# A change to a kernel

A Trainium2 kernel in raw Bass. Each change is traced through the code before it is run; then its result is given, and at the end why.

## The inputs

From the reference program:

~~~python
kernel_name = 'mk_macaron_d2_jaxref_r8_55f65a'
~~~

The reference program's inputs, by name, type and shape:

~~~text
L0_attn_x: float32 [8, 256, 128]
L0_attn_W_q: float32 [128, 1024]
L0_attn_W_k: float32 [128, 1024]
L0_attn_W_v: float32 [128, 1024]
L0_attn_W_o: float32 [1024, 128]
L0_ffn_Wr: float32 [128, 8]
L0_ffn_norm_w: float32 [8, 128]
L0_ffn_Wg: float32 [8, 128, 256]
L0_ffn_Wu: float32 [8, 128, 256]
L0_ffn_Wd: float32 [8, 256, 128]
L0_ffn_f_norm: float32 [128]
L0_ffn_fWg: float32 [128, 64]
L0_ffn_fWu: float32 [128, 64]
L0_ffn_fWd: float32 [64, 128]
L1_attn_W_q: float32 [128, 128]
L1_attn_W_k: float32 [128, 128]
L1_attn_W_v: float32 [128, 128]
L1_attn_W_o: float32 [128, 128]
L1_ffn_gate_w: float32 [128, 8]
L1_ffn_gate_b: float32 [8]
L1_ffn_sh_w1: float32 [128, 512]
L1_ffn_sh_b1: float32 [512]
L1_ffn_sh_w2: float32 [512, 128]
L1_ffn_sh_b2: float32 [128]
L1_ffn_ew1: float32 [8, 128, 512]
L1_ffn_eb1: float32 [8, 512]
L1_ffn_ew2: float32 [8, 512, 128]
L1_ffn_eb2: float32 [8, 128]
~~~

## The kernel

This version passes the check below. Parts that the changes do not touch are left out, as marked.

~~~python
from contextlib import ExitStack
import concourse.bass as bass
from concourse import mybir
F32 = mybir.dt.float32
F32R = mybir.dt.float32r
BF16 = mybir.dt.bfloat16
ALU = mybir.AluOpType
ACT = mybir.ActivationFunctionType
AX = mybir.AxisListType
P = 128
NB, T = 8, 256
NT = NB * T // P
TOK = NB * T
W512 = 512
NC = TOK // W512
NE = 8
SEQ = NE + 1
CAP = 512
NM = 4
MISC = 8
LN_EPS = 1e-5
RMS_EPS = 1e-6
def layer_norm(nc, g, sb, sem, mixture, split=True):
    x, xr, PS = g["x"], g["xr"], g["PS"]
# ... lines 25 to 37 left out
    def pool_part(pool):
        pool.memset(eps_ln[:], LN_EPS).then_inc(s_eps, 1)
        pool.memset(eps_rms[:], RMS_EPS).then_inc(s_eps, 1)
    def act_part(act):
# ... lines 42 to 48 left out
        for k in range(NC):
            cols = slice(k * W512, (k + 1) * W512)
            act.wait_ge(s_tr, k + 1)
            act.activation(g["xT"][:, cols], PS[:, k, :], ACT.Copy).then_inc(s_xT, 1)
            if split:
                act.activation(g["xhi"][:, cols], PS[:, k, :], ACT.Copy).then_inc(s_xT, 1)
    def dve_part(dve):
        n = [0]
        def then(ins):
            n[0] += 1
            ins.then_inc(s_ln, 1)
            dve.wait_ge(s_ln, n[0])
# ... lines 61 to 64 left out
        dve.tensor_tensor(m2[:], st[:, :, 2], st[:, :, 5], ALU.add)
        then(dve.tensor_tensor(diff[:], st[:, :, 1], st[:, :, 4], ALU.subtract))
        then(dve.tensor_tensor(diff[:], diff[:], diff[:], ALU.mult))
        then(dve.scalar_tensor_tensor(out=m2[:], in0=diff[:], scalar=P / 4.0, in1=m2[:],
# ... lines 69 to 81 left out
        def low(k):
            cols = slice(k * W512, (k + 1) * W512)
            dve.wait_ge(s_xT, 2 * (k + 1))
            dve.tensor_tensor(g["xlo"][:, cols], g["xT"][:, cols], g["xhi"][:, cols].bitcast(F32),
                              ALU.subtract).then_inc(s_xlo, 1)
        for t in range(NT):
            dve.tensor_scalar(xr[:, t, :], x[:, t, :], mean[:, t:t + 1], row_scale[:, t:t + 1],
                              ALU.subtract, ALU.mult).then_inc(s_xr, 1)
            if split and t % 4 == 3 and t > 8:
                low(t // 4 - 2)
# ... lines 92 to 94 left out
    def pe_part(pe):
        for t in range(NT):
            pe.wait_ge(s_xr, t + 1)
            ins = pe.transpose(PS[:, t // 4, (t % 4) * P:(t % 4 + 1) * P], xr[:, t, :], g["ident"][:])
            if t % 4 == 3:
                ins.then_inc(s_tr, 1)
    return pool_part, act_part, dve_part, pe_part, rms, s_xT, s_xlo
def mixture_block(nc, g, tag, kind, weights):
    x, xr, PS = g["x"], g["xr"], g["PS"]
    A = kind == "A"
    NF = 2 if A else 4
    NF0 = 1 if A else 4
    QF = 2 if A else 1
    UP = NM * P
    WC = UP + NF * P + MISC
    LAST = SEQ - 1
    with ExitStack() as c:
        def sb(name, shape, dt=F32):
            return c.enter_context(nc.sbuf_tensor(f"{tag}_{name}", shape, dt))
        def sem(name):
            return g["sem"](f"{tag}_{name}")
# ... lines 116 to 129 left out
        wrow = [sb(f"wrow{i}", [P, TOK]) for i in range(3)]
        gate = [sb(f"gate{i}", [P, NF, W512]) for i in range(2)] if A else None
        hid = [sb(f"hid{i}", [P, NF, W512]) for i in range(2)]
        hhi = [sb(f"hhi{i}", [P, NF, W512], F32R) for i in range(2)]
        hlo = [sb(f"hlo{i}", [P, NF, W512], F32R) for i in range(2)]
        part = [sb(f"part{i}", [P, W512]) for i in range(2)]
        acc = sb("acc", [P, TOK])
        kept = sb("kept", [P, TOK])
# ... lines 138 to 165 left out
        SPLIT = 6 if A else 5
        n_first, n_second = (1, 2) if A else (2, 1)
        block = c.enter_context(nc.Block())
        def banks(n):
            return QF * feats(n)
        def feats(n):
            return 0 if isinstance(n, int) and n == 0 else NC * NF0 + (n - 1) * (NC * NF)
        def low(engine, n, k):
            first = isinstance(n, int) and n == 0
            nf = NF0 if first else NF
            if not (first and k < 2):
                engine.wait_ge(s_down, 4 * n + k - 1)
            for m in range(nf):
                engine.wait_ge(s_hhi if A else s_gelu, feats(n) + nf * k + m + 1)
                engine.tensor_tensor(hlo[k % 2][:, m, :], hid[k % 2][:, m, :], hhi[k % 2][:, m, :].bitcast(F32),
                                     ALU.subtract).then_inc(s_lo, 1)
        @block.sync
        def _(sp):
            def load(n, i):
                sp.dma_start(raw[i][:], weights[bass.ds(n, 1)].rearrange("a p c -> (a p) c")).then_inc(s_raw[i], 16)
            load(0, 0)
            load(1, 1)
            with sp.Fori(2, LAST, 2) as n:
                sp.wait_ge(s_down, 4 * n - 4)
                load(n, 0)
                sp.wait_ge(s_down, 4 * n)
                load(n + 1, 1)
            sp.wait_ge(s_down, 4 * LAST - 4)
            load(LAST, 0)
        @block.gpsimd
        def _(pool):
            one = g["ones"][:, 0:1]
            def split(n, i, reused):
                at = n * SPLIT
                pool.wait_ge(s_raw[i], 8 * n + (16 if i == 0 else 8))
                if reused:
# ... lines 202 to 214 left out
                pool.tensor_tensor(dnhi[i][:], dn, one.to_broadcast([P, NF * P]), ALU.mult).then_inc(s_split, 1)
                pool.wait_ge(s_split, at + SPLIT - 2)
                pool.tensor_tensor(uplo[i][:], src, uphi[i][:].bitcast(F32), ALU.subtract).then_inc(s_split, 1)
                pool.tensor_tensor(dnlo[i][:], dn, dnhi[i][:].bitcast(F32), ALU.subtract).then_inc(s_split, 1)
                if A:
                    pool.wait_ge(s_split, at + SPLIT - 1)
            def weigh_acc(k, cols):
                pool.wait_ge(s_part, 4 + k + 1)
                pool.wait_ge(s_rowc, k + 1)
                pool.tensor_tensor(acc[:, cols], acc[:, cols], wrow[1][:, cols], ALU.mult).then_inc(s_comb, 1)
            def add_kept(k, cols):
                pool.wait_ge(s_part, 4 + k + 1)
                pool.wait_ge(s_rowc, (8 if A else 0) + k + 1)
                pool.tensor_tensor(kept[:, cols], kept[:, cols], wrow[2 if A else 1][:, cols],
                                   ALU.mult).then_inc(s_comb, 1)
                if A:
                    pool.wait_ge(s_comb, 4 + 2 * k + 1)
                    pool.wait_ge(s_acc, 4 + k)
                else:
                    pool.wait_ge(s_comb, 2 * k + 1)
                pool.tensor_tensor(acc[:, cols], acc[:, cols], kept[:, cols], ALU.add).then_inc(s_comb, 1)
            def add_bias(k, cols):
                pool.wait_ge(s_rowc, 8 + k + 1)
                pool.wait_ge(s_acc, 4 + k)
                pool.tensor_tensor(acc[:, cols], acc[:, cols], wrow[2][:, cols], ALU.add).then_inc(s_comb, 1)
            def add_rows(k, cols):
                tiles = slice(4 * k, 4 * k + 4)
                by = (g["fscale"][:, tiles].unsqueeze(2) if A else half[:].unsqueeze(2)).to_broadcast([P, 4, P])
                pool.tensor_tensor(xr[:, tiles, :], xr[:, tiles, :], by, ALU.mult).then_inc(s_skip, 1)
                pool.wait_ge(s_skip, 2 * k + 1)
                pool.tensor_tensor(x[:, tiles, :], x[:, tiles, :], xr[:, tiles, :], ALU.add).then_inc(s_skip, 1)
            first_extra, second_extra = (weigh_acc, add_kept) if A else (add_kept, add_bias)
            def add(n, extra=None, count=0):
                for k in range(NC):
                    cols = slice(k * W512, (k + 1) * W512)
                    if extra:
                        extra(k, cols)
                    pool.wait_ge(s_part, 4 * n + k + 1)
                    if count:
                        pool.wait_ge(s_comb, (0 if n == 2 else 4 * n_first) + count * (k + 1))
                    if not (isinstance(n, int) and n == 2 and k == 0):
                        pool.wait_ge(s_acc, 4 * n - 8 + k)
                    pool.tensor_tensor(acc[:, cols], acc[:, cols], part[k % 2][:], ALU.add).then_inc(s_acc, 1)
# ... lines 258 to 278 left out
        def _(pe):
            def group(k):
                return slice(k * W512, (k + 1) * W512)
            def up(n, i, k):
                nf = NF0 if isinstance(n, int) and n == 0 else NF
# ... lines 284 to 301 left out
            def down(n, i, k):
                first = isinstance(n, int) and n == 0
                nf = NF0 if first else NF
                pe.wait_ge(s_lo, feats(n) + nf * (k + 1))
                if not (first and k < 2):
                    pe.wait_ge(s_part, 4 * n + k - 1)
                for f in range(nf):
                    w, bank = slice(f * P, (f + 1) * P), PS[:, k % 2, :]
                    pe.matmul(bank, dnhi[i][:, w], hhi[k % 2][:, f, :], start=f == 0, stop=False)
                    pe.matmul(bank, dnlo[i][:, w], hhi[k % 2][:, f, :], start=False, stop=False)
                    ins = pe.matmul(bank, dnhi[i][:, w], hlo[k % 2][:, f, :], start=False, stop=f == nf - 1)
                ins.then_inc(s_down, 1)
            def rows(at, which, reuse):
                for k in range(NC):
                    if reuse or k >= 2:
                        pe.wait_ge(s_rowc, at + k - 1)
                    pe.matmul(PS[:, 2 + k % 2, :], which[:], g["wT"][:, group(k)], start=True, stop=True).then_inc(s_row, 1)
            def one_pass(n, i):
                up(n, i, 0)
                down(n - 1, 1 - i, NC - 1)
                rows(4 * n, pick[i], True)
                for k in range(1, NC):
                    up(n, i, k)
                    down(n, i, k - 1)
# ... lines 326 to 387 left out
        def _(act):
            def copy_rows(at, i, reuse=False):
                if reuse:
                    act.wait_ge(s_part, at - 4)
                    if i == 1:
                        act.wait_ge(s_comb, 4 * n_first)
                for k in range(NC):
                    act.wait_ge(s_row, at + k + 1)
                    act.activation(wrow[i][:, k * W512:(k + 1) * W512], PS[:, 2 + k % 2, :], ACT.Copy).then_inc(s_rowc, 1)
            def step(n, i, k):
                first = isinstance(n, int) and n == 0
# ... lines 399 to 415 left out
                if A:
                    if not (first and k < 2):
                        act.wait_ge(s_down, 4 * n + k - 1)
                    for m in range(nf):
                        act.wait_ge(s_gu, feats(n) + nf * k + m + 1)
                        act.activation(hhi[k % 2][:, m, :], hid[k % 2][:, m, :], ACT.Copy).then_inc(s_hhi, 1)
            def one_pass(n, i):
                step(n, i, 0)
                copy_rows(4 * n, i, True)
                for k in range(1, NC):
                    step(n, i, k)
            act_norm(act)
            act.wait_ge(s_lmax, 1)
            act.activation(ex[:], lg[:], ACT.Exp).then_inc(s_ex, 1)
            for k in range(NC):
                step(0, 0, k)
            for k in range(NC):
                step(1, 1, k)
            for k in range(NC):
                act.wait_ge(s_wtr, k + 1)
                act.activation(g["wT"][:, k * W512:(k + 1) * W512], PS[0:32, 2 + k % 2, :], ACT.Copy).then_inc(s_wT, 1)
            step(2, 0, 0)
            copy_rows(0, 1)
            step(2, 0, 1)
            copy_rows(4, 0)
            step(2, 0, 2)
            copy_rows(8, 2)
            step(2, 0, 3)
            with act.Fori(3, LAST - 1, 2) as n:
                one_pass(n, 1)
                one_pass(n + 1, 0)
            one_pass(LAST - 1, 1)
            one_pass(LAST, 0)
        @block.vector
        def _(dve):
            n_rt = [0]
            def then(ins):
                n_rt[0] += 1
                ins.then_inc(s_rt, 1)
                dve.wait_ge(s_rt, n_rt[0])
            def over(a):
                return a.unsqueeze(2).to_broadcast([P, NT, NE])
            def route_logits():
                dve.wait_ge(s_logit, 1)
                logits = PS[:, 2, 0:NT * NE].rearrange("p (t e) -> p t e", e=NE)
                if A:
                    then(dve.tensor_tensor(lg[:], logits, over(rms[:]), ALU.mult))
                else:
                    gb = g["gate_b"][:].unsqueeze(1).to_broadcast([P, NT, NE])
                    then(dve.tensor_tensor(lg[:], logits, gb, ALU.add))
                then(dve.tensor_reduce(mx[:], lg[:], AX.X, ALU.max))
                dve.tensor_tensor(lg[:], lg[:], over(mx[:]), ALU.subtract).then_inc(s_lmax, 1)
            def route_softmax():
                dve.wait_ge(s_ex, 1)
                then(dve.tensor_reduce(sm[:], ex[:], AX.X, ALU.add))
                then(dve.reciprocal(rs[:], sm[:]))
                then(dve.tensor_tensor(pr[:], ex[:], over(rs[:]), ALU.mult))
            def route_top(i):
                left = pr if i == 0 else rank
                order = g["order"][:].unsqueeze(1).to_broadcast([P, NT, NE])
                then(dve.tensor_reduce(mx[:], left[:], AX.X, ALU.max))
                then(dve.tensor_tensor(tot[:], left[:], over(mx[:]), ALU.is_equal))
                then(dve.tensor_tensor(tot[:], tot[:], order, ALU.mult))
                then(dve.tensor_reduce(mx[:], tot[:], AX.X, ALU.max))
                if i == 0:
                    then(dve.tensor_tensor(top[:], tot[:], over(mx[:]), ALU.is_equal))
                    then(dve.scalar_tensor_tensor(out=rank[:], in0=top[:], scalar=-2.0, in1=pr[:],
                                                  op0=ALU.mult, op1=ALU.add))
                else:
                    then(dve.tensor_tensor(tot[:], tot[:], over(mx[:]), ALU.is_equal))
                    dve.tensor_tensor(sel[:], top[:], tot[:], ALU.add).then_inc(s_sel, 1)
            def route_chosen():
                dve.wait_ge(s_sel, 1)
                then(dve.tensor_tensor(pr[:], pr[:], sel[:], ALU.mult))
                then(dve.tensor_reduce(sm[:], pr[:], AX.X, ALU.add))
            def route_places():
                if not A:
                    return
                dve.wait_ge(s_cum, 2)
                cum = PS[:, 3, 0:NT * NE].rearrange("p (t e) -> p t e", e=NE)
                then(dve.tensor_copy(tot[:], PS[:, 3, NT * NE:2 * NT * NE].rearrange("p (t e) -> p t e", e=NE)))
                then(dve.tensor_tensor(rank[:], cum, tot[:], ALU.subtract))
                a, b = tot, tmp
                step = 1
                while step < NT:
                    dve.tensor_copy(b[:, 0:step, :], a[:, 0:step, :])
                    then(dve.tensor_tensor(b[:, step:, :], a[:, step:, :], a[:, 0:NT - step, :], ALU.add))
                    a, b = b, a
                    step *= 2
                then(dve.tensor_tensor(rank[:], rank[:], a[:], ALU.add))
            def route_weights():
                dve.wait_ge(s_clear, 2)
                if A:
                    then(dve.scalar_tensor_tensor(out=rank[:], in0=rank[:], scalar=CAP - 0.5, in1=sel[:],
                                                  op0=ALU.is_gt, op1=ALU.mult))
                    then(dve.tensor_reduce(wfull[:, :, 0], rank[:], AX.X, ALU.max))
                    then(dve.tensor_scalar(rs[:], wfull[:, :, 0], -1.0, 1.0, ALU.mult, ALU.add))
                    dve.tensor_tensor(wfull[:, :, 1:SEQ], pr[:], over(rs[:]), ALU.mult)
                    then(dve.tensor_tensor(sm[:], sm[:], rs[:], ALU.mult))
                    then(dve.tensor_scalar(sm[:], sm[:], 0.5, 0.5, ALU.mult, ALU.add))
                    dve.tensor_tensor(g["fscale"][:], sm[:], rms[:], ALU.mult)
                else:
                    then(dve.tensor_scalar(sm[:], sm[:], 1e-9, None, ALU.add))
                    then(dve.reciprocal(rs[:], sm[:]))
                    dve.tensor_tensor(wfull[:, :, 1:SEQ], pr[:], over(rs[:]), ALU.mult)
                    then(dve.memset(wfull[:, :, 0:1], 1.0))
                then(dve.tensor_copy(whi[:], wfull[:]))
                dve.tensor_copy(wpack[:, :, 0:16], whi[:].bitcast(F32))
                dve.tensor_tensor(wpack[:, :, 16:32], wfull[:], whi[:].bitcast(F32), ALU.subtract).then_inc(s_wp, 1)
            def hidden(n, k):
                first = isinstance(n, int) and n == 0
                nf = NF0 if first else NF
                if A:
                    for m in range(nf):
                        at = feats(n) + nf * k + m
                        q = 2 * (nf * k + m) + 1
                        dve.wait_ge(s_gelu, at + 1)
                        dve.wait_ge(s_ring, banks(n) + q + 1)
                        dve.tensor_tensor(hid[k % 2][:, m, :], gate[k % 2][:, m, :], PS[:, 4 + q % 4, :],
                                          ALU.mult).then_inc(s_gu, 1)
            def weigh(n, i, k):
                cols = slice(k * W512, (k + 1) * W512)
                zero, one = (isinstance(n, int) and n == m for m in (0, 1))
                dve.wait_ge(s_down, 4 * n + k + 1)
                if zero or one:
                    dve.tensor_copy((kept if A == zero else acc)[:, cols], PS[:, k % 2, :]).then_inc(s_part, 1)
                    return
                two = isinstance(n, int) and n == 2
                dve.wait_ge(s_rowc, (4 if two else 4 * n) + k + 1)
                if not (two and k < 2):
                    dve.wait_ge(s_acc, 4 * n + k - 9)
                dve.tensor_tensor(part[k % 2][:], PS[:, k % 2, :], wrow[i][:, cols], ALU.mult).then_inc(s_part, 1)
            def one_pass(n, i):
                for k in range(NC):
                    hidden(n, k)
                    low(dve, n, k)
                    if k:
                        weigh(n, i, k - 1)
                    else:
                        weigh(n - 1, 1 - i, NC - 1)
            def early(n, k):
                hidden(n, k)
                if A and n == k == 1:
                    dve.wait_ge(s_lo, feats(1) + NF)
                if not A or (n and k):
                    low(dve, n, k)
                if k:
                    weigh(n, n, k - 1)
                elif n:
                    weigh(0, 0, NC - 1)
            dve_norm(dve)
            route_logits()
            early(0, 0)
            route_softmax()
            early(0, 1)
            route_top(0)
            early(0, 2)
            early(0, 3)
            route_top(1)
            early(1, 0)
            route_chosen()
            early(1, 1)
            route_places()
            early(1, 2)
            route_weights()
            early(1, 3)
            one_pass(2, 0)
            with dve.Fori(3, LAST - 1, 2) as n:
                one_pass(n, 1)
                one_pass(n + 1, 0)
            one_pass(LAST - 1, 1)
            one_pass(LAST, 0)
            weigh(LAST, 0, NC - 1)
            for k in range(NC):
                tiles = slice(4 * k, 4 * k + 4)
                dve.wait_ge(s_back, k + 1)
                got = PS[:, 4 + k, :].rearrange("p (t d) -> p t d", t=4)
                dve.scalar_tensor_tensor(out=x[:, tiles, :], in0=got, scalar=0.5, in1=x[:, tiles, :],
                                         op0=ALU.mult, op1=ALU.add).then_inc(s_fin, 1)
def hla_block(nc, g, tag, W):
    x, PS = g["x"], g["PS"]
    HP = 8
    UN = 2 * HP
    DK = 64
    BLK = 3 * P
    with ExitStack() as c:
        def sb(name, shape, dt=F32):
            return c.enter_context(nc.sbuf_tensor(f"{tag}_{name}", shape, dt))
        def sem(name):
            return g["sem"](f"{tag}_{name}")
        pool_norm, act_norm, dve_norm, pe_norm, _, s_xT, s_xlo = layer_norm(nc, g, sb, sem, None)
        w = {n: sb("w" + n, [P, HP * P]) for n in "qkv"}
        whi = {n: sb("whi" + n, [P, HP * P], F32R) for n in "qkv"}
        wlo = {n: sb("wlo" + n, [P, HP * P], F32R) for n in "qkv"}
        wo = sb("wo", [P, HP, P])
        xbhi, xblo = sb("xbhi", [P, W512], F32R), sb("xblo", [P, W512], F32R)
        V = sb("V", [P, 4, HP * P])
        qT = [sb(f"qT{i}", [P, W512]) for i in range(2)]
        kT = [sb(f"kT{i}", [P, W512]) for i in range(2)]
        Am = [sb(f"Am{i}", [P, 2, BLK]) for i in range(2)]
        Wm = [sb(f"Wm{i}", [P, 2, BLK]) for i in range(2)]
        OT = sb("OT", [P, HP, W512])
        s_w = {n: sem("s_w" + n) for n in "qkvo"}
        s_whi = sem("s_whi")
        s_wlo = sem("s_wlo")
        s_xb = sem("s_xb")
        s_proj = sem("s_proj")
        s_evac = sem("s_evac")
        s_A = sem("s_A")
        s_Am = sem("s_Am")
        s_W = sem("s_W")
        s_Wm = sem("s_Wm")
        s_O = sem("s_O")
        s_OT = sem("s_OT")
        s_res = sem("s_res")
        block = c.enter_context(nc.Block())
        @block.sync
        def _(sp):
            for n in "qkv":
                sp.dma_start(w[n][:], W[n]).then_inc(s_w[n], 16)
            sp.dma_start(wo[:], W["o"]).then_inc(s_w["o"], 16)
        @block.gpsimd
        def _(pool):
            pool_norm(pool)
            for i, n in enumerate("qkv"):
                pool.wait_ge(s_w[n], 16)
                pool.tensor_tensor(whi[n][:], w[n][:], g["ones"][:, 0:1].to_broadcast([P, HP * P]),
                                   ALU.mult).then_inc(s_whi, 1)
                pool.wait_ge(s_whi, i + 1)
                pool.tensor_tensor(wlo[n][:], w[n][:], whi[n][:].bitcast(F32), ALU.subtract).then_inc(s_wlo, 1)
        @block.scalar
        def _(act):
            act_norm(act)
            with act.Fori(0, NC) as it:
                def copy(dst, j, bank):
                    act.wait_ge(s_proj, 26 * it + j + 1)
                    act.activation(dst, PS[:, bank, :], ACT.Copy).then_inc(s_evac, 1)
                def copy_qk(h):
                    j = 0 if h == 0 else 8 + 2 * h
                    if h >= 2:
                        act.wait_ge(s_A, 32 * it + 4 * (h - 1))
                    copy(qT[h % 2][:], j, 0)
                    copy(kT[h % 2][:], j + 1, 1)
                def copy_o(h):
                    act.wait_ge(s_O, UN * it + 2 * h + 2)
                    act.activation(OT[:, h, :], PS[:, 6 + h % 2, :], ACT.Copy).then_inc(s_OT, 1)
                copy_qk(0)
                for j in range(8):
                    copy(V[:, j // 2, j % 2 * W512:(j % 2 + 1) * W512], 2 + j, j % 2)
                copy_qk(1)
                for h in range(HP):
                    if h + 2 < HP:
                        copy_qk(h + 2)
                    copy_o(h)
        @block.vector
        def _(dve):
            dve_norm(dve)
            dve.wait_ge(s_xlo, NC)
            with dve.Fori(0, NC) as it:
                dve.tensor_copy(xbhi[:], g["xhi"][:, bass.ds(it * W512, W512)]).then_inc(s_xb, 1)
                dve.tensor_copy(xblo[:], g["xlo"][:, bass.ds(it * W512, W512)]).then_inc(s_xb, 1)
                def mask(u, full, done, dst, bank, used):
                    for h in range(2):
                        n = 32 * it + 2 * u + h
                        dve.wait_ge(full, n + 1)
                        if used is not None:
                            dve.wait_ge(*used(h))
                        dve.tensor_tensor(dst[u % 2][:, h, :], PS[:, bank + h, 0:BLK], g["tri"][:],
                                          ALU.mult).then_inc(done, 1)
                def mask_a(u):
                    mask(u, s_A, s_Am, Am, 2, (lambda h: (s_W, 32 * it + 2 * u - 4 + h + 1)) if u >= 2 else None)
                def mask_w(u):
                    mask(u, s_W, s_Wm, Wm, 4, (lambda h: (s_O, UN * it + u - 1)) if u >= 2 else None)
                mask_a(0)
                for u in range(UN):
                    if u + 1 < UN:
                        mask_a(u + 1)
                    mask_w(u)
                for j in range(2):
                    dve.wait_ge(s_proj, 26 * it + 24 + j + 1)
                    rows = x[:, bass.ds(it * 4 + 2 * j, 2), :]
                    dve.tensor_tensor(rows, rows, PS[:, j, 0:2 * P].rearrange("p (t d) -> p t d", t=2),
                                      ALU.add).then_inc(s_res, 1)
        @block.tensor
        def _(pe):
            def proj(bank, lhs, rhs):
                (lh, ll), (rh, rl) = lhs, rhs
                pe.matmul(PS[:, bank, :], lh, rh, start=True, stop=False)
                pe.matmul(PS[:, bank, :], lh, rl, start=False, stop=False)
                pe.matmul(PS[:, bank, :], ll, rh, start=False, stop=True).then_inc(s_proj, 1)
            pe_norm(pe)
            pe.wait_ge(s_wlo, 3)
            pe.wait_ge(s_w["o"], 16)
            pe.wait_ge(s_xlo, NC)
            with pe.Fori(0, NC) as it:
                turn = bass.ds(it * W512, W512)
                def proj_qk(h):
                    j = 0 if h == 0 else 8 + 2 * h
                    for i, n in enumerate("qk"):
                        if j + i >= 2:
                            pe.wait_ge(s_evac, 24 * it + j + i - 1)
                        cols = slice(h * P, (h + 1) * P)
                        proj(i, (whi[n][:, cols], wlo[n][:, cols]), (g["xhi"][:, turn], g["xlo"][:, turn]))
                def proj_v(j):
                    rows, cols = slice(j // 2 * P, (j // 2 + 1) * P), slice(j % 2 * W512, (j % 2 + 1) * W512)
                    pe.wait_ge(s_evac, 24 * it + j + 1)
                    proj(j % 2, (xbhi[:, rows], xblo[:, rows]), (whi["v"][:, cols], wlo["v"][:, cols]))
                def scores(u):
                    h, b = divmod(u, 2)
                    pe.wait_ge(s_evac, 24 * it + (2 if h == 0 else 10 + 2 * h))
                    for i in range(2):
                        if u:
                            pe.wait_ge(s_Am, 32 * it + 2 * u - 2 + i + 1)
                        d, at = slice(i * DK, (i + 1) * DK), b * T
                        k, q = kT[h % 2][d, :], qT[h % 2][d, :]
                        pe.matmul(PS[:, 2 + i, 0:T], k[:, at:at + P], q[:, at:at + T], start=True, stop=True)
                        pe.matmul(PS[:, 2 + i, T:BLK], k[:, at + P:at + T], q[:, at + P:at + T],
                                  start=True, stop=True).then_inc(s_A, 1)
                def square(u):
                    for i in range(2):
                        pe.wait_ge(s_Am, 32 * it + 2 * u + i + 1)
                        if u:
                            pe.wait_ge(s_Wm, 32 * it + 2 * u - 2 + i + 1)
                        a = Am[u % 2][:, i, :]
                        pe.matmul(PS[:, 4 + i, 0:T], a[:, 0:P], a[:, 0:T], start=True, stop=True)
                        pe.matmul(PS[:, 4 + i, T:BLK], a[:, P:T], a[:, P:T], start=True, stop=False)
                        pe.matmul(PS[:, 4 + i, T:BLK], a[:, T:BLK], a[:, T:BLK],
                                  start=False, stop=True).then_inc(s_W, 1)
                def output(u):
                    h, b = divmod(u, 2)
                    if u == 0:
                        pe.wait_ge(s_evac, 24 * it + 10)
                    if b == 0 and h >= 2:
                        pe.wait_ge(s_OT, HP * it + h - 1)
                    pe.wait_ge(s_Wm, 32 * it + 2 * u + 2)
                    bank, at = PS[:, 6 + h % 2, :], b * T
                    for j in range(2):
                        for i in range(2):
                            d = slice(i * DK, (i + 1) * DK)
                            v = V[:, 2 * b + j, (2 * h + i) * DK:(2 * h + i + 1) * DK]
                            wm = Wm[u % 2][:, i, :]
                            src = wm[:, 0:T] if j == 0 else wm[:, T:BLK]
                            ins = pe.matmul(bank[d, at + j * P:at + T], v, src, start=(b == 0 and j == 0),
                                            stop=(b == 1 and j == 1), skip_group_check=True)
                    ins.then_inc(s_O, 1)
                pe.wait_ge(s_xb, 2 * it + 2)
                proj_qk(0)
                for j in range(8):
                    proj_v(j)
                scores(0)
                for u in range(UN):
                    if u % 2 == 0 and u // 2 + 1 < HP:
                        proj_qk(u // 2 + 1)
                    if u + 1 < UN:
                        scores(u + 1)
                    square(u)
                    if u:
                        output(u - 1)
                output(UN - 1)
                pe.wait_ge(s_OT, HP * it + HP)
                for j in range(2):
                    for t in range(2):
                        for h in range(HP):
                            rows = slice((2 * j + t) * P, (2 * j + t + 1) * P)
                            ins = pe.matmul(PS[:, j, t * P:(t + 1) * P], OT[:, h, rows], wo[:, h, :],
                                            start=(h == 0), stop=(h == HP - 1))
                    ins.then_inc(s_proj, 1)
def attention_block(nc, g, tag, W, cst):
    x, PS = g["x"], g["PS"]
    G, J = 4, 4
    H, DH = 16, 8
    SCALE = DH ** -0.5
    BLK = 3 * P
    with ExitStack() as c:
        def sb(name, shape, dt=F32):
            return c.enter_context(nc.sbuf_tensor(f"{tag}_{name}", shape, dt))
        def sem(name):
            return g["sem"](f"{tag}_{name}")
        pool_norm, act_norm, dve_norm, pe_norm, _, s_xT, _ = layer_norm(nc, g, sb, sem, None, split=False)
        w = sb("w", [P, 4, P])
        wrot = sb("wrot", [P, 2, P])
        cs = sb("cs", [P, 2 * T])
        spread = sb("spread", [P, 4, G, P])
        spreadr = sb("spreadr", [P, 4, G, P], F32R)
        unit = sb("unit", [P, H, P])
        unitr = sb("unitr", [P, H, P], F32R)
        maskf = sb("maskf", [P, 4 * P])
        maskb = sb("maskb", [P, 4 * P], BF16)
        identb = sb("identb", [P, P], BF16)
        xb = [sb(f"xb{i}", [P, T]) for i in range(2)]
        tq = sb("tq", [P, 2, 2 * T])
        qk = sb("qk", [P, 2, T])
        qkhi, qklo = sb("qkhi", [P, 2, T], F32R), sb("qklo", [P, 2, T], F32R)
        S = [sb(f"S{i}", [P, 2, G, T], F32R) for i in range(2)]
        V = [sb(f"V{i}", [P, 2, H, 32]) for i in range(2)]
        nmax = sb("nmax", [P, 2, H])
        nhi = sb("nhi", [P, 2, H], F32R)
        mp = sb("mp", [P, 2, 32])
        mT = [sb(f"mT{i}", [P, BLK], F32R) for i in range(2)]
        PT = sb("PT", [P, G, J, BLK])
        OT = sb("OT", [P, G, T])
        rden = sb("rden", [P, 2, H])
        at = sb("at", [P, 2, P])
        atT = sb("atT", [P, 2, P])
        s_w = sem("s_w")
        s_set = sem("s_set")
        s_setp = sem("s_setp")
        s_xb = sem("s_xb")
        s_proj = sem("s_proj")
        s_v = sem("s_v")
        s_rot = sem("s_rot")
        s_hi = sem("s_hi")
        s_spread = sem("s_spread")
        s_S = sem("s_S")
        s_s1 = sem("s_s1")
        s_mx = sem("s_mx")
        s_mp = sem("s_mp")
        s_mtr = sem("s_mtr")
        s_mT = sem("s_mT")
        s_s2 = sem("s_s2")
        s_p = sem("s_p")
        s_pv = sem("s_pv")
        s_ot = sem("s_ot")
        s_otr = sem("s_otr")
        s_at = sem("s_at")
        s_atr = sem("s_atr")
        s_atT = sem("s_atT")
        s_o = sem("s_o")
        s_res = sem("s_res")
        SETUP = 8
        block = c.enter_context(nc.Block())
        @block.sync
        def _(sp):
            for dst, src in ((w, W), (cs, cst["cs"]), (spread, cst["spread"]), (unit, cst["unit"]), (maskf, cst["mask"])):
                sp.dma_start(dst[:], src).then_inc(s_w, 16)
        @block.gpsimd
        def _(pool):
            pool_norm(pool)
            for i in range(2):
                pool.memset(V[i][:], 0.0).then_inc(s_setp, 1)
            for i in range(2):
                pool.memset(mT[i][:].bitcast(F32), 0.0).then_inc(s_setp, 1)
        @block.scalar
        def _(act):
            def high(m):
                act.wait_ge(s_rot, 3 * m + 2)
                act.activation(qkhi[:], qk[:], ACT.Copy).then_inc(s_hi, 1)
            def split_values(m, i):
                act.wait_ge(s_proj, 2 * m + 2)
                act.activation(V[i][:, :, :, 0:DH], PS[:, 6, 0:T].rearrange("p (t h d) -> p t h d", t=2, d=DH),
                               ACT.Copy).then_inc(s_v, 1)
            def spread_copies(m, i, bs):
                for b in bs:
                    act.wait_ge(s_spread, 4 * m + b + 1)
                    act.activation(S[i][:, b % 2, b // 2 * 2:b // 2 * 2 + 2, :],
                                   PS[:, 7 - b % 2, :].rearrange("p (g t) -> p g t", g=2), ACT.Copy).then_inc(s_S, 1)
            def maxima(m, i):
                act.wait_ge(s_mtr, m + 1)
                act.activation(mT[i][0:32, P:BLK], PS[0:32, 6, 0:T], ACT.Copy).then_inc(s_mT, 1)
                act.activation(mT[i][0:32, 0:P], PS[0:32, 6, P:T], ACT.Copy).then_inc(s_mT, 1)
            def exps(n, bs):
                for b in bs:
                    act.wait_ge(s_s2, 8 * n + b + 1)
                    if not (isinstance(n, int) and n == 0):
                        act.wait_ge(s_pv, 4 * n - 3 + b // 2)
                    gq, j = b // 2, b % 2 * 2
                    act.activation(PT[:, gq, j:j + 2, :], PS[:, j:j + 2, P:W512], ACT.Exp, scale=SCALE).then_inc(s_p, 1)
            def transposed(t):
                act.wait_ge(s_atr, t + 1)
                act.activation(atT[:], PS[:, 4, 0:T].rearrange("p (t q) -> p t q", t=2), ACT.Copy).then_inc(s_atT, 1)
            def turn(n, i, front=True, tail=True):
                exps(n, (0,))
                if front:
                    high(n + 1)
                exps(n, (1,))
                if front:
                    split_values(n + 1, 1 - i)
                exps(n, (2,))
                if tail:
                    transposed(n - 1)
                if front:
                    spread_copies(n + 1, 1 - i, (0, 1))
                exps(n, (3,))
                if front:
                    spread_copies(n + 1, 1 - i, (2, 3))
                exps(n, (4, 5, 6, 7))
                if front:
                    maxima(n + 1, 1 - i)
            act_norm(act)
            act.wait_ge(s_setp, 4)
            act.wait_ge(s_set, SETUP)
            high(0)
            split_values(0, 0)
            spread_copies(0, 0, range(4))
            maxima(0, 0)
            turn(0, 0, tail=False)
            with act.Fori(0, NB // 2 - 1) as pair_of_turns:
                n = 2 * pair_of_turns + 1
                turn(n, 1)
                turn(n + 1, 0)
            turn(NB - 1, 1, front=False)
            transposed(NB - 1)
        @block.vector
        def _(dve):
            def rows_in_place(m, i):
                dve.tensor_copy(xb[i][:], g["xT"][:, m * T:(m + 1) * T] if isinstance(m, int)
                                else g["xT"][:, bass.ds(m * T, T)]).then_inc(s_xb, 1)
            def rotate(m):
                dve.wait_ge(s_proj, 2 * m + 1)
                both = cs[:].unsqueeze(1).to_broadcast([P, 2, 2 * T])
                dve.tensor_tensor(tq[:], PS[:, 6:8, :], both, ALU.mult).then_inc(s_rot, 1)
                dve.wait_ge(s_rot, 3 * m + 1)
                dve.tensor_tensor(qk[:], tq[:, :, 0:T], tq[:, :, T:2 * T], ALU.add).then_inc(s_rot, 1)
            def rests(m):
                dve.wait_ge(s_hi, m + 1)
                dve.tensor_tensor(qklo[:], qk[:], qkhi[:].bitcast(F32), ALU.subtract).then_inc(s_rot, 1)
            def maxima(m, bs):
                for b in bs:
                    qt, a, j = b % 2, b // 8, b // 2 % 4
                    dve.wait_ge(s_s1, 16 * m + b + 1)
                    K = P * (qt + 1)
                    src = PS[:, 6 + b % 2, :].rearrange("p (g k) -> p g k", g=2)[:, :, 0:K]
                    dst = nmax[:, qt, :].rearrange("p (g j) -> p g j", j=J)[:, 2 * a:2 * a + 2, j]
                    dve.tensor_reduce(dst, src, AX.X, ALU.max, negate=True).then_inc(s_mx, 1)
            def pack(m):
                dve.wait_ge(s_mx, 16 * m + 16)
                dve.tensor_copy(nhi[:], nmax[:]).then_inc(s_mp, 1)
                dve.wait_ge(s_mp, 3 * m + 1)
                dve.tensor_copy(mp[:, :, 0:H], nhi[:].bitcast(F32)).then_inc(s_mp, 1)
                dve.tensor_tensor(mp[:, :, H:2 * H], nmax[:], nhi[:].bitcast(F32), ALU.subtract).then_inc(s_mp, 1)
            def weighted_values(n, b):
                dve.wait_ge(s_pv, 4 * n + 2 * b + 2)
                dve.tensor_copy(OT[:, 2 * b:2 * b + 2, :],
                                PS[:, 4 + b, :].rearrange("p (g t) -> p g t", g=2)).then_inc(s_ot, 1)
            def normalised(t):
                for qt in range(2):
                    dve.wait_ge(s_otr, 2 * t + qt + 1)
                    got = PS[:, 4 + qt, :].rearrange("p (h d) -> p h d", d=32)
                    dve.reciprocal(rden[:, qt, :], got[:, :, DH]).then_inc(s_at, 1)
                    dve.wait_ge(s_at, 4 * t + 2 * qt + 1)
                    dve.tensor_tensor(at[:, qt, :].rearrange("p (h d) -> p h d", d=DH), got[:, :, 0:DH],
                                      rden[:, qt, :].unsqueeze(2).to_broadcast([P, H, DH]),
                                      ALU.mult).then_inc(s_at, 1)
            def residual(t):
                dve.wait_ge(s_o, t + 1)
                rows = x[:, bass.ds(2 * t, 2), :]
                dve.tensor_tensor(rows, rows, PS[:, 5, 0:T].rearrange("p (t d) -> p t d", t=2),
                                  ALU.add).then_inc(s_res, 1)
# ... lines 964 to 1009 left out
        def _(pe):
            def project(m):
                cols = bass.ds(m * T, T)
                for p in (1, 0):
                    if p == 0 and not (isinstance(m, int) and m == 0):
                        pe.wait_ge(s_mT, 2 * m)
                    pe.matmul(PS[:, 6 + p, 0:T], w[:, p, :], g["xT"][:, cols], start=True, stop=True)
                    ins = pe.matmul(PS[:, 6 + p, T:2 * T], wrot[:, p, :], g["xT"][:, cols], start=True, stop=True)
                ins.then_inc(s_proj, 1)
            def project_v(m, i):
                pe.wait_ge(s_xb, m + 1)
                pe.wait_ge(s_rot, 3 * m + 1)
                for t in range(2):
                    ins = pe.matmul(PS[:, 6, t * P:(t + 1) * P], xb[i][:, t * P:(t + 1) * P], w[:, 2, :],
                                    start=True, stop=True)
                ins.then_inc(s_proj, 1)
            def spread_out(m, bs):
                pe.wait_ge(s_rot, 3 * m + 3)
                for b in bs:
# ... lines 1029 to 1032 left out
                    for e in range(2):
                        p, gr = b % 2, b // 2 * 2 + e
                        dst = PS[:, 7 - b % 2, e * T:(e + 1) * T]
                        pe.matmul(dst, spreadr[:, 2 * p, gr, :], qkhi[:, p, :], start=True, stop=False)
                        ins = pe.matmul(dst, spreadr[:, 2 * p + 1, gr, :], qklo[:, p, :], start=False, stop=True)
                    ins.then_inc(s_spread, 1)
            def scores_down(m, i, bs):
# ... lines 1040 to 1054 left out
            def maxima(m):
                pe.wait_ge(s_mp, 3 * m + 3)
                for t in range(2):
                    ins = pe.transpose(PS[0:32, 6, t * P:(t + 1) * P], mp[:, t, :], g["ident"][:])
                ins.then_inc(s_mtr, 1)
            def scores(n, i, b):
                gr = b // 2
                if b == 0:
                    pe.wait_ge(s_mT, 2 * n + 2)
                if not (isinstance(n, int) and n == 0 and b < 2):
                    pe.wait_ge(s_p, 8 * n + b - 1)
                for e in range(2):
                    j = b % 2 * 2 + e
                    pe.matmul(PS[:, j, P:W512], unitr[:, 4 * gr + j, :], mT[i][:], start=True, stop=False,
                              skip_group_check=True)
                    pe.matmul(PS[:, j, P:3 * P], identb[:], maskb[:, 2 * P:4 * P], start=False, stop=False,
                              skip_group_check=True)
                for e in range(2):
                    j = b % 2 * 2 + e
                    r = slice(32 * j, 32 * j + 32)
                    pe.matmul(PS[:, j, 0:T], S[i][r, 1, gr, P:T], S[i][r, 0, gr, :],
                              start=False, stop=True, skip_group_check=True)
                    ins = pe.matmul(PS[:, j, T:2 * T], S[i][r, 1, gr, 0:P], S[i][r, 0, gr, :],
                                    start=False, stop=True, skip_group_check=True)
                ins.then_inc(s_s2, 1)
            def values(n, i, gr):
                pe.wait_ge(s_p, 8 * n + 2 * gr + 2)
                if gr % 2 == 0 and not (isinstance(n, int) and n == 0):
                    pe.wait_ge(s_res if gr else s_atT, n)
                for k in range(2):
                    for j in range(J):
                        dst = PS[32 * j:32 * j + 32, 4 + gr // 2, gr % 2 * T + k * P:(gr % 2 + 1) * T]
                        src = PT[:, gr, j, P:BLK] if k == 0 else PT[:, gr, j, 0:P]
                        ins = pe.matmul(dst, V[i][:, k, 4 * gr + j, :], src, start=(gr % 2 == 0 and k == 0),
                                        stop=(k == 1), skip_group_check=True)
                ins.then_inc(s_pv, 1)
            def token_major(t):
                pe.wait_ge(s_ot, 2 * t + 2)
                for qt in range(2):
                    for gr in range(G):
                        ins = pe.transpose(PS[:, 4 + qt, gr * P:(gr + 1) * P], OT[:, gr, qt * P:(qt + 1) * P],
                                           g["ident"][:])
                    ins.then_inc(s_otr, 1)
            def transposed(t):
                pe.wait_ge(s_at, 4 * t + 4)
                for qt in range(2):
                    ins = pe.transpose(PS[:, 4, qt * P:(qt + 1) * P], at[:, qt, :], g["ident"][:])
                ins.then_inc(s_atr, 1)
            def output(t):
                pe.wait_ge(s_atT, t + 1)
                for qt in range(2):
                    ins = pe.matmul(PS[:, 5, qt * P:(qt + 1) * P], atT[:, qt, :], w[:, 3, :], start=True, stop=True)
                ins.then_inc(s_o, 1)
# ... lines 1108 to 1154 left out
def macaron(nc, a, out, stages=6):
    with ExitStack() as ctx:
        def sb(name, shape, dt=F32):
            return ctx.enter_context(nc.sbuf_tensor(name, shape, dt))
        g = {
# ... lines 1160 to 1162 left out
            "PS": ctx.enter_context(nc.psum_tensor("PS", [P, 8, W512], F32)),
# ... lines 1164 to 1168 left out
        s_in = ctx.enter_context(nc.semaphore("s_in"))
        s_out = ctx.enter_context(nc.semaphore("s_out"))
        tokens = "(t p) d -> p t d"
        held = []
        def sem(name):
            held.append(nc.alloc_semaphore(name))
            return held[-1]
        g["sem"] = sem
        with nc.Block() as block:
            @block.sync
            def _(sp):
                sp.dma_start(g["x"][:], a["x"].rearrange(tokens, p=P)).then_inc(s_in, 16)
                for name in small:
                    sp.dma_start(g[name][:], a[name]).then_inc(s_in, 16)
                sp.wait_ge(s_in, 16 * (len(small) + 1))
        def mixture(kind, tag):
            mixture_block(nc, g, tag, kind, a["mix" + kind])
        def hla():
            hla_block(nc, g, "h", {n: a["hla_w" + n] for n in "qkvo"})
        def attention():
            attention_block(nc, g, "a", a["att_w"], {"cs": a["cs"], "spread": a["spread"], "unit": a["unit"], "mask": a["mask"]})
# ... lines 1190 to 1201 left out
            def _(sp):
                sp.dma_start(out.rearrange(tokens, p=P), g["x"][:]).then_inc(s_out, 16)
                sp.wait_ge(s_out, 16)
def _constants():
# ... lines 1206 to 1208 left out
    H, DH = 16, 8
# ... lines 1210 to 1212 left out
    later = np.where(i[:, None] < i[None, :], off, f(0))
    laterT = later.T.copy()
    j = np.arange(NE)
    c = {
        "ident": np.eye(P, dtype=f), "strict": (i[:, None] < i[None, :]).astype(f), "ones": one,
        "tri": np.concatenate([le, one, le], 1),
        "order": np.tile((NE - j).astype(f)[None], (P, 1)),
# ... lines 1220 to 1225 left out
    spread = np.zeros((P, 4, 4, P), f)
    for part, terms in enumerate(((0, 1), (2, 3), (0, 2), (1, 3))):
        for gr in range(4):
            for jj in range(4):
# ... lines 1230 to 1239 left out
def _layout(inputs):
# ... lines 1241 to 1250 left out
    FA = v["L0_ffn_Wg"].shape[2]
# ... lines 1252 to 1282 left out
def kernel(**inputs):
# ... lines 1284 to 1289 left out
    args = {k[3:]: nc.dram_tensor(k, z.shape, _mybir.dt.from_np(z.dtype), kind="ExternalInput").ap()
            for k, z in arrays.items()}
    out = nc.dram_tensor("out", (TOK, P), _mybir.dt.float32, kind="ExternalOutput").ap()
# ... lines 1293 to 1296 left out
~~~

## The check

Each version is built for the chip and then run in the instruction-level simulator with its race detector on. The run must end, and the outputs must be finite and agree with the reference within bounds. A version can fail by a data race, a semaphore race, a deadlock, NaN or inf, wrong values, a read of memory that it has not written, or a refusal by the build. The simulator fills memory that was never written with NaN and refuses most reads of bytes that still belong to an earlier tile. The race detector takes semaphore waits and drains, with what follows from them, as order. Queue order serves between TensorE's matmuls and transposes, except in the row-tile case below; on another engine it does not order a compute instruction's write after an earlier compute instruction's read, whatever the distance. It also counts as data races, when nothing orders them, two engines on one PSUM bank and 32-partition quadrant, reads included; two matmuls from different row tiles of one tiling mode into one bank and quadrant; and two Pool instructions in which different Q7 cores both read or both write the same 16 partitions, the cores being counted from each operand's start partition. A wait on an engine's compute instruction covers its earlier compute instructions. Most reads of SBUF or PSUM bytes last written under another tensor's name are refused, padding included.

## Change 1, to the kernel above

~~~diff
--- before.py
+++ after.py
@@ -612,7 +612,11 @@
         V = sb("V", [P, 4, HP * P])
         qT = [sb(f"qT{i}", [P, W512]) for i in range(2)]
         kT = [sb(f"kT{i}", [P, W512]) for i in range(2)]
+        qkhi = [sb(f"qkhi{i}", [P, 2, W512], F32R) for i in range(2)]
+        qklo = [sb(f"qklo{i}", [P, 2, W512], F32R) for i in range(2)]
         Am = [sb(f"Am{i}", [P, 2, BLK]) for i in range(2)]
+        Ahi = [sb(f"Ahi{i}", [P, 2, T], F32R) for i in range(2)]
+        Alo = [sb(f"Alo{i}", [P, 2, T], F32R) for i in range(2)]
         Wm = [sb(f"Wm{i}", [P, 2, BLK]) for i in range(2)]
         OT = sb("OT", [P, HP, W512])
         s_w = {n: sem("s_w" + n) for n in "qkvo"}
@@ -621,6 +625,9 @@
         s_xb = sem("s_xb")
         s_proj = sem("s_proj")
         s_evac = sem("s_evac")
+        s_qklo = sem("s_qklo")
+        s_Ahi = sem("s_Ahi")
+        s_Alo = sem("s_Alo")
         s_A = sem("s_A")
         s_Am = sem("s_Am")
         s_W = sem("s_W")
@@ -654,8 +661,15 @@
                     j = 0 if h == 0 else 8 + 2 * h
                     if h >= 2:
                         act.wait_ge(s_A, 32 * it + 4 * (h - 1))
-                    copy(qT[h % 2][:], j, 0)
-                    copy(kT[h % 2][:], j + 1, 1)
+                    for i, full in ((0, qT), (1, kT)):
+                        act.wait_ge(s_proj, 26 * it + j + i + 1)
+                        act.activation(qkhi[h % 2][:, i, :], PS[:, i, :], ACT.Copy)
+                        act.activation(full[h % 2][:], PS[:, i, :], ACT.Copy).then_inc(s_evac, 1)
+                def high_a(u):
+                    act.wait_ge(s_Am, 32 * it + 2 * u + 2)
+                    if u >= 2:
+                        act.wait_ge(s_W, 32 * it + 2 * u - 2)
+                    act.activation(Ahi[u % 2][:], Am[u % 2][:, :, 0:T], ACT.Copy).then_inc(s_Ahi, 1)
                 def copy_o(h):
                     act.wait_ge(s_O, UN * it + 2 * h + 2)
                     act.activation(OT[:, h, :], PS[:, 6 + h % 2, :], ACT.Copy).then_inc(s_OT, 1)
@@ -663,9 +677,14 @@
                 for j in range(8):
                     copy(V[:, j // 2, j % 2 * W512:(j % 2 + 1) * W512], 2 + j, j % 2)
                 copy_qk(1)
+                high_a(0)
+                high_a(1)
                 for h in range(HP):
                     if h + 2 < HP:
                         copy_qk(h + 2)
+                    if h + 1 < HP:
+                        high_a(2 * h + 2)
+                        high_a(2 * h + 3)
                     copy_o(h)
         @block.vector
         def _(dve):
@@ -686,10 +705,30 @@
                     mask(u, s_A, s_Am, Am, 2, (lambda h: (s_W, 32 * it + 2 * u - 4 + h + 1)) if u >= 2 else None)
                 def mask_w(u):
                     mask(u, s_W, s_Wm, Wm, 4, (lambda h: (s_O, UN * it + u - 1)) if u >= 2 else None)
+                def low_qk(h):
+                    j = 0 if h == 0 else 8 + 2 * h
+                    for i, full in ((0, qT), (1, kT)):
+                        dve.wait_ge(s_evac, 24 * it + j + i + 1)
+                        if h >= 2:
+                            dve.wait_ge(s_A, 32 * it + 4 * (h - 1))
+                        dve.tensor_tensor(qklo[h % 2][:, i, :], full[h % 2][:], qkhi[h % 2][:, i, :].bitcast(F32),
+                                          ALU.subtract).then_inc(s_qklo, 1)
+                def low_a(u):
+                    dve.wait_ge(s_Ahi, UN * it + u + 1)
+                    if u >= 2:
+                        dve.wait_ge(s_W, 32 * it + 2 * u - 2)
+                    dve.tensor_tensor(Alo[u % 2][:], Am[u % 2][:, :, 0:T], Ahi[u % 2][:].bitcast(F32),
+                                      ALU.subtract).then_inc(s_Alo, 1)
+                low_qk(0)
                 mask_a(0)
+                low_a(0)
+                low_qk(1)
                 for u in range(UN):
                     if u + 1 < UN:
                         mask_a(u + 1)
+                        if u % 2 == 0 and 2 <= u // 2 + 1 < HP:
+                            low_qk(u // 2 + 1)
+                        low_a(u + 1)
                     mask_w(u)
                 for j in range(2):
                     dve.wait_ge(s_proj, 26 * it + 24 + j + 1)
@@ -722,22 +761,27 @@
                     proj(j % 2, (xbhi[:, rows], xblo[:, rows]), (whi["v"][:, cols], wlo["v"][:, cols]))
                 def scores(u):
                     h, b = divmod(u, 2)
-                    pe.wait_ge(s_evac, 24 * it + (2 if h == 0 else 10 + 2 * h))
+                    pe.wait_ge(s_qklo, 2 * HP * it + 2 * h + 2)
                     for i in range(2):
                         if u:
                             pe.wait_ge(s_Am, 32 * it + 2 * u - 2 + i + 1)
                         d, at = slice(i * DK, (i + 1) * DK), b * T
                         k, q = kT[h % 2][d, :], qT[h % 2][d, :]
-                        pe.matmul(PS[:, 2 + i, 0:T], k[:, at:at + P], q[:, at:at + T], start=True, stop=True)
+                        hi, lo = qkhi[h % 2][d, :, :], qklo[h % 2][d, :, :]
+                        for n, (kk, qq) in enumerate(((hi, hi), (hi, lo), (lo, hi))):
+                            pe.matmul(PS[:, 2 + i, 0:T], kk[:, 1, at:at + P], qq[:, 0, at:at + T],
+                                      start=n == 0, stop=n == 2)
                         pe.matmul(PS[:, 2 + i, T:BLK], k[:, at + P:at + T], q[:, at + P:at + T],
                                   start=True, stop=True).then_inc(s_A, 1)
                 def square(u):
+                    pe.wait_ge(s_Alo, UN * it + u + 1)
                     for i in range(2):
-                        pe.wait_ge(s_Am, 32 * it + 2 * u + i + 1)
                         if u:
                             pe.wait_ge(s_Wm, 32 * it + 2 * u - 2 + i + 1)
                         a = Am[u % 2][:, i, :]
-                        pe.matmul(PS[:, 4 + i, 0:T], a[:, 0:P], a[:, 0:T], start=True, stop=True)
+                        hi, lo = Ahi[u % 2][:, i, :], Alo[u % 2][:, i, :]
+                        for n, (aa, bb) in enumerate(((hi, hi), (hi, lo), (lo, hi))):
+                            pe.matmul(PS[:, 4 + i, 0:T], aa[:, 0:P], bb, start=n == 0, stop=n == 2)
                         pe.matmul(PS[:, 4 + i, T:BLK], a[:, P:T], a[:, P:T], start=True, stop=False)
                         pe.matmul(PS[:, 4 + i, T:BLK], a[:, T:BLK], a[:, T:BLK],
                                   start=False, stop=True).then_inc(s_W, 1)
~~~

### Trace

1. The hunks, in order.
- Hunk 1: new SBUF buffers `qkhi[2]` and `qklo[2]` of [128,2,512] F32R, and `Ahi[2]` and `Alo[2]` of [128,2,256] F32R.
- Hunk 2: semaphores `s_qklo`, `s_Ahi`, `s_Alo`.
- Hunk 3 (ACT): `copy_qk` reads banks 0 and 1 twice, into `qkhi` and `qT`/`kT`; new `high_a(u)` copies `Am` to `Ahi`.
- Hunk 4 (ACT): calls of `high_a` before and inside the h loop.
- Hunk 5 (DVE): new `low_qk` and `low_a`, with their places in the u loop.
- Hunk 6 (PE): `scores` waits on `s_qklo` instead of `s_evac`, with three F32R matmuls into columns 0:T of bank 2+i; `square` waits on `s_Alo` instead of `s_Am`, with three F32R matmuls into bank 4+i.

2. Space. Added per partition: 2·4096 + 2·4096 + 2·2048 + 2·2048 = 24576 bytes. The block's printed buffers were w/whi/wlo 36 KiB, wo 4, xb 4, V 16, qT/kT 8, Am 6, Wm 6, OT 16, so 96 KiB, now 120. The shared token buffers x, xr, xT, xhi, xlo and wT, if 8 KiB each, add about 48 KiB, and the constants a few. That is near 172 KiB, well under about 208 usable (the Trainium skill, SBUF page). The left-out allocations in `macaron` and `layer_norm` prevent an exact total, but the margin is wide.

3. Operand legality. `qkhi[h % 2][:, i, :]` is [128,512], like `PS[:, i, :]`. `hi = qkhi[h % 2][d, :, :]` is [64,2,512]; `kk[:, 1, at:at + P]` is K, since `(1, kT)` fills index 1, and `qq[:, 0, ...]` is Q. In `square`, `aa[:, 0:P]` against `bb` of 256 columns matches the former `a[:, 0:P]`, `a[:, 0:T]`. Every F32R operand is written by an instruction whose output is F32R: ACT for the hi buffers, DVE for the lo buffers. No group mixes F32 with F32R: the T:BLK matmuls stay F32 in their own groups. DVE inputs all start at partition 0. Nothing illegal is visible.

4. PSUM groups. Does the second `start=True` in bank 2+i spoil the first? The three products to 0:T run start, middle, stop; then T:BLK starts. A start clears has_written bits over the bank, not data (Trainium skill, PSUM page), and 0:T receives nothing more afterwards. `square` has the same sequence. For row tiles, i=0 uses rows 0-63 into bank 2, and i=1 rows 64-127 into bank 3, so no bank receives two row tiles.

5. Counts per outer trip. `s_qklo`: 8 heads × 2 = 16 = `2 * HP`, and `scores` wants 2h+2. `s_Ahi` and `s_Alo`: 16 = `UN`. `s_evac`: 2+8+14 = 24, unchanged, because the added hi activation has no increment. `low_qk(1)` wants 24it+11 and +12, which `copy_qk(1)` (j=10) makes. Each new semaphore has a single incrementing engine, with increments in order.

6. Deadlock, first trips. PE `proj_qk(0)` leads to ACT evac 1, 2, then `low_qk(0)` and s_qklo=2. `proj_v` and the V copies reach evac 10. `scores(0)` gives s_A=2, and `mask_a(0)` s_Am=2. DVE now blocks in `low_a(0)` on s_Ahi ≥ 1. ACT must first pass `copy_qk(1)`, which needs s_proj 11 and 12. PE issues `proj_qk(1)` at u=0, before `square(0)`, waiting only for evac 9 and 10. So `high_a(0)` runs, then `low_a(0)` and `low_qk(1)`. `scores(1)` needs qklo 2 and Am 1, 2; `mask_a(1)` gives Am 4; `high_a(1)` and `low_a(1)` follow. `square(0)` has Alo 1, then `mask_w(0)`.

7. Is there a cycle at u=1? DVE does `mask_a(2)` once `scores(2)` (qklo 4) is done, then blocks in `low_a(2)` on Ahi 3. ACT reaches `high_a(2)` only after `copy_qk(2)`, which needs `proj_qk(2)` from PE u=2. PE gets there through `square(1)` (Alo 2, Wm 1-2, all already made) and `output(0)` (Wm 2). `proj_qk(2)` needs evac 11, 12. The chain moves: `high_a(2)` has Am 6 and W 2, then `low_a(2)`, then `mask_w(1)`.

8. u=2 and the middle. DVE: `mask_a(3)` (s_A 8, W 4), `low_qk(2)` (evac 13, 14; s_A 4), `low_a(3)` from `high_a(3)` (Am 8, W 4). ACT then waits in `copy_o(0)` for s_O=2, `output(1)`, which needs Wm 4 from `mask_w(1)`. In general `copy_o(h)` needs `output(2h+1)` in PE turn 2h+2; PE by then requires at most `low_a(2h+2)` in `square`, whose `high_a` precedes `copy_o(h)` in ACT's list. `scores(2h+4)`, in PE turn 2h+3, needs `low_qk(h+2)`, which DVE does at u=2h+2. For h=5 that is `low_qk(7)` at u=12 before `scores(14)` at PE turn 13.

9. Last trip. At h=6 there is no `copy_qk`; `high_a(14)` needs Am 30 and W 26, `high_a(15)` Am 32 and W 28. `copy_o(6)` needs s_O 14, `copy_o(7)` s_O 16. DVE makes `mask_w(15)` after `low_a(15)`. Everything finishes, and s_OT reaches 8 for the output projection.

10. Overwrites of `qkhi`, `qT`, `kT`. `copy_qk(h)` for h≥2 waits s_A 4(h-1): exactly the end of `scores(2h-3)`, the last use of head h-2. DVE's `low_qk(h-2)` reads are covered because those scores waited on `s_qklo`. For heads 0 and 1 in the next outer trip, ACT waits for s_proj from a projection that PE issues after all the previous trip's scores; a wait on that engine covers its earlier instructions. `qklo`: `low_qk(h)` repeats the s_A wait for h≥2, and its evac wait carries the same chain at the wrap.

11. `Ahi`/`Alo`/`Am`. `high_a(u)` and `low_a(u)` wait s_W 2u-2, the end of `square(u-2)`: u=2 gives 2, u=15 gives 28. At the wrap, `high_a(0)` waits s_Am from `mask_a(0)`, behind s_A of the new `scores(0)`, which follows the old `square(14)` and `square(15)`. Now ACT also reads `Am`: can `mask_a(u+2)` overwrite it early? It waits s_W of `square(u)`, which waited Alo(u), which waited Ahi(u), so ACT's read is done. `low_a` reading `Am` on DVE is not left to queue order: mask → s_Am → ACT → s_Ahi → DVE orders it.

12. Removed waits. Dropping `s_evac` from `scores` leaves the F32 T:BLK reads of `qT` and `kT`; `s_qklo` 2h+2 implies both evacs. Dropping `s_Am` from `square` leaves `a[:, P:T]` reads; `s_Alo` u+1 covers both `mask_a(u)` halves, earlier on DVE. The s_Am waits in `scores` that free banks 2 and 3 remain.

13. Bank conflicts on 0 and 1. The extra ACT read precedes the copy carrying `s_evac`. `proj_qk(h)` waits evac j+i-1, so h=2 bank 0 waits for 11, the second read of head 1. Both reads are over before PE writes.

14. Values. hi·hi + hi·lo + lo·hi omits only lo·lo; Q and K projections already use that form in `proj`. `s - hi` is formed from the same fp32 copy that ACT rounded. The error should stay near fp32 rounding, though the check's bounds are not printed.

15. Forecast: a pass. The riskiest new access is ACT's read of `Am` in `high_a` against the later `mask_a(u+2)`; it is closed by `pe.wait_ge(s_Alo, UN * it + u + 1)` together with the s_W wait in `mask_a`. The remaining doubt is precision and the unprinted allocations.

Verdict before the run: it passes the check (chance of passing: 90 in 100).

### Result

The version passed the check.

## Why change 1 passed

A near version failed with a data race:

~~~text
PsumBankConflict: PSUM bank conflict (core 0): PE WRITE(PS) and the earlier Activation READ(PS) both use PSUM bank 0, partitions 0-31, and nothing orders them: the earlier instruction is Activation instruction #200 and engine PE is only synchronized with Activation instructions through #199.
Prior Instruction I-2448 : ACT Activation out=[dt.float32r@h_qkhi0_set:[[1024, 128], [1, 512]]] in=[dt.float32@PS_set:[[4096, 128], [1, 512]], 0, 1, 0] func=ActivationFunctionType.Copy  update:S[h_s_qkhi]++1
[cut]
~~~

From that version to this one:

~~~diff
--- before.py
+++ after.py
@@ -626,5 +626,4 @@
         s_proj = sem("s_proj")
         s_evac = sem("s_evac")
-        s_qkhi = sem("s_qkhi")
         s_qklo = sem("s_qklo")
         s_Ahi = sem("s_Ahi")
@@ -663,8 +662,8 @@
                     if h >= 2:
                         act.wait_ge(s_A, 32 * it + 4 * (h - 1))
-                    copy(qT[h % 2][:], j, 0)
-                    act.activation(qkhi[h % 2][:, 0, :], PS[:, 0, :], ACT.Copy).then_inc(s_qkhi, 1)
-                    copy(kT[h % 2][:], j + 1, 1)
-                    act.activation(qkhi[h % 2][:, 1, :], PS[:, 1, :], ACT.Copy).then_inc(s_qkhi, 1)
+                    for i, full in ((0, qT), (1, kT)):
+                        act.wait_ge(s_proj, 26 * it + j + i + 1)
+                        act.activation(qkhi[h % 2][:, i, :], PS[:, i, :], ACT.Copy)
+                        act.activation(full[h % 2][:], PS[:, i, :], ACT.Copy).then_inc(s_evac, 1)
                 def high_a(u):
                     act.wait_ge(s_Am, 32 * it + 2 * u + 2)
@@ -679,9 +678,12 @@
                     copy(V[:, j // 2, j % 2 * W512:(j % 2 + 1) * W512], 2 + j, j % 2)
                 copy_qk(1)
+                high_a(0)
+                high_a(1)
                 for h in range(HP):
-                    high_a(2 * h)
-                    high_a(2 * h + 1)
                     if h + 2 < HP:
                         copy_qk(h + 2)
+                    if h + 1 < HP:
+                        high_a(2 * h + 2)
+                        high_a(2 * h + 3)
                     copy_o(h)
         @block.vector
@@ -705,6 +707,7 @@
                     mask(u, s_W, s_Wm, Wm, 4, (lambda h: (s_O, UN * it + u - 1)) if u >= 2 else None)
                 def low_qk(h):
+                    j = 0 if h == 0 else 8 + 2 * h
                     for i, full in ((0, qT), (1, kT)):
-                        dve.wait_ge(s_qkhi, 2 * HP * it + 2 * h + i + 1)
+                        dve.wait_ge(s_evac, 24 * it + j + i + 1)
                         if h >= 2:
                             dve.wait_ge(s_A, 32 * it + 4 * (h - 1))
~~~

The easiest place to break is the second ACT read of PSUM banks 0 and 1 in `copy_qk`. PE reuses those banks after `pe.wait_ge(s_evac, 24 * it + j + 1)` in `proj_v` and `pe.wait_ge(s_evac, 24 * it + j + i - 1)` in `proj_qk`, so the last ACT read of a bank before those writes must be covered by `s_evac`, unless another wait covers it.

In the near version, `copy(qT[h % 2][:], j, 0)` raised `s_evac`, and the `qkhi` activation came after it, raising only `s_qkhi`. For head 0, PE did not wait on that second read before `proj_v(0)` wrote bank 0 behind evac 1; from head 1 on, the `s_qklo` wait in `scores` comes before the bank's next writer and covers it. The message says so: the prior read is the Activation into `h_qkhi0_set` with update `S[h_s_qkhi]++1`, number 200, and PE is synchronized only through 199, likely the copy into `qT` just before it.

In this version the `qkhi` activation comes first, without an increment, and `act.activation(full[h % 2][:], PS[:, i, :], ACT.Copy).then_inc(s_evac, 1)` follows. The rule is the check's own: a wait on an engine's compute instruction covers its earlier compute instructions. So the unchanged PE wait covers both reads, and `low_qk` can wait on `s_evac` for both `qkhi` and the full copy.

The other risk, `Ahi`, `Alo` and `Am` reuse, closes through `pe.wait_ge(s_Alo, UN * it + u + 1)` and the `s_W` waits.

On a chip. No chip run of this version is shown, and a pass in the simulator leaves that open.

The trace in hindsight. The forecast was right. Step 13 decided it: the extra read precedes the copy that carries `s_evac`, and for h=2 on bank 0 the wait is for 8+4-1 = 11, the first evacuation of head 1. The near version failed at another place, which step 13 leaves out: `proj_v(0)`, which waits only for evac 1 before it writes the bank that head 0's read into `h_qkhi0` still uses. The trace ranked the `Am` read as riskier. Recounts agree: 24576 added bytes, 24 `s_evac`, 16 `s_qklo`, 16 `s_Alo` per trip.

Step 14 is loose for Q and K: `qkhi` is rounded from PSUM, and `qklo` subtracts it from the separate fp32 copy of the same values in `qT` or `kT`.

Step 2 rested partly on left-out allocations; the pass settles space, and it settles the doubt about precision for the check's inputs.

To carry over. When a second reader of a PSUM bank is added on the same engine beside an existing evacuation, check that what the bank's next writer waits on covers the later of the two reads: an increment on that read or on a later compute instruction of that engine, or one that follows from a wait on such an increment or from a drain of that engine.
